# Two transformer layers: attention and gated feed-forward blocks, normalised and residual

A Trainium2 kernel in Tile, and a series of changes to it. Each change is traced through the code, then its result is given.

The kernel keeps all 16 token tiles (two batches of eight) in `x_sb` and runs layer 0 in groups of four tiles: attention within each token, then a feed-forward block whose weights are quantised on the chip. Layer 1's causal attention runs as 16 tasks, one per batch, 512-query group `Q` and key-value head `g`, with projected queries and keys staged in DRAM and reloaded into `q4` and `k4` tiles. For each step `prob_step` issues one key tile's scores and exponentials, `value_step` follows one step later, `scores_up_to` runs the maxima of later tasks ahead, and `due` holds projections and output parts for fixed steps. The written order is kept on PE and Pool by `manual_schedule`, while data dependencies and the slot counts of each tag order the rest. A last phase computes the layer 1 feed-forward block and stores the result.

## The inputs

The reference program's inputs, by name, type and shape:

~~~text
L0_attn_x: float32 [2, 1024, 512]
L0_attn_Wq: float32 [512, 512]
L0_attn_bq: float32 [512]
L0_attn_Wkv: float32 [512, 128]
L0_attn_bkv: float32 [128]
L0_ffn_w1: float32 [1408, 512]
L0_ffn_w2: float32 [1408, 512]
L0_ffn_w3: float32 [512, 1408]
L1_attn_q_w: float32 [512, 512]
L1_attn_kv_w: float32 [256, 512]
L1_attn_c_w: float32 [512, 512]
L1_ffn_w_gate: float32 [512, 2048]
L1_ffn_w_up: float32 [512, 2048]
L1_ffn_w_down: float32 [2048, 512]
~~~

## The kernel

This version passes the check below. Parts that the changes do not touch are left out, as marked.

~~~python
import math
from contextlib import ExitStack
import concourse.bass as bass
import concourse.tile as tile
from concourse import mybir
from concourse.masks import make_causal_mask, make_identity
from concourse._compat import with_exitstack
F32 = mybir.dt.float32
BF16 = mybir.dt.bfloat16
F32R = mybir.dt.float32r
I32 = mybir.dt.int32
AF = mybir.ActivationFunctionType
ALU = mybir.AluOpType
AX = mybir.AxisListType
PSUM = bass.MemoryType.PSUM
P = 128
GT = 4
EPS_LN = 1e-5
@with_exitstack
def two_layer_sandwich(
    ctx: ExitStack,
    tc: tile.TileContext,
# ... lines 23 to 41 left out
):
    nc = tc.nc
    B, T, D = x.shape
    NT = B * T // P
    NG = NT // GT
    TB = T // P
    DC = D // P
    GW = GT * P
    H0 = f0_w1.shape[1]
    HC = H0 // P
    NS = f1_wd.shape[0]
    FF = NS * 4 * P
    xf = x.flatten_outer_dims().rearrange("(t p) d -> p t d", p=P)
    of = out.flatten_outer_dims().rearrange("(t p) d -> p t d", p=P)
    keep = ctx.enter_context(tc.tile_pool(name="keep", bufs=1))
    ps = ctx.enter_context(tc.tile_pool(name="ps", bufs=4, space=PSUM))
    n_o, n_ring = [0], [0]
    def ps_a(name):
        return ps.tile([P, 512], F32, tag="a", name=name)
    def ps_v(name):
        return ps.tile([P, 512], F32, tag="v", name=name, bufs=1)
    def ps_o(name):
        n_o[0] += 1
        if n_o[0] % 4 == 0:
            return ps_v(name)
        return ps.tile([P, 512], F32, tag="o", name=name, bufs=3)
    def ring(name, dtype=F32, shape=(P, 512)):
        n_ring[0] += 1
        if (n_ring[0] - 1) % 7 % 2:
            return ps.tile(list(shape), dtype, tag="o", name=name, bufs=3)
        return ps.tile(list(shape), dtype, tag="a", name=name)
    def ring8(name):
        n_ring[0] += 1
        k = (n_ring[0] - 1) % 8
        if k == 7:
            return ps_v(name)
        if k % 2:
            return ps.tile([P, 512], F32, tag="o", name=name, bufs=3)
        return ps_a(name)
    bank = [ps_a]
    ident = keep.tile([P, P], F32, tag="ident", name="ident")
    make_identity(nc, ident)
    ones = keep.tile([P, P], F32, tag="ones", name="ones")
    nc.gpsimd.memset(ones, 1.0)
    eps_t = keep.tile([P, 1], F32, tag="eps", name="eps_t")
    nc.gpsimd.memset(eps_t, EPS_LN)
    warm = keep.tile([P, 1], F32, tag="warm", name="warm")
    nc.scalar.activation(warm, eps_t, AF.Sqrt)
    x_sb = keep.tile([P, NT, D], F32, tag="x", name="x_sb")
    aw_stack, l0_stack, p0_stack = ExitStack(), ExitStack(), ExitStack()
    p0 = p0_stack.enter_context(tc.tile_pool(name="p0", bufs=1, side="right"))
    w0 = l0_stack.enter_context(tc.tile_pool(name="w0", bufs=1))
    s0 = l0_stack.enter_context(tc.tile_pool(name="s0", bufs=2))
    wq0 = p0.tile([P, DC, D], F32, tag="wq0", name="wq0")
    nc.scalar.dma_start(out=wq0, in_=a0_wq.rearrange("(c p) f -> p c f", p=P))
    wkv0 = p0.tile([P, DC, P], F32, tag="wkv0", name="wkv0")
    nc.scalar.dma_start(out=wkv0, in_=a0_wkv.rearrange("(c p) f -> p c f", p=P))
    w1 = w0.tile([P, DC, H0], F32R, tag="w1", name="w1")
    w2 = w0.tile([P, DC, H0], F32R, tag="w2", name="w2")
    w3 = w0.tile([P, HC, D], F32R, tag="w3", name="w3")
    def big(name, dtype):
        return s0.tile([P, DC * H0], dtype, tag="raw", name=name)
    def load_x(t0, t1):
        for t in range(t0, t1):
            nc.sync.dma_start(out=x_sb[:, t, :], in_=xf[:, t, :])
# ... lines 107 to 117 left out
    bias = p0.tile([64, D + P], F32R, tag="bias", name="bias")
    ones_r = p0.tile([64, P], F32R, tag="ones_r", name="ones_r")
    braw = s0.tile([P, 2 * GW], F32, tag="hl", name="braw", bufs=4)[:64, : D + P]
    bhi = s0.tile([P, 2 * GW], F32R, tag="hl", name="bhi", bufs=4)[:64, : D + P]
# ... lines 122 to 133 left out
    def ln_stats(pool, srcs, name, roots=True):
        n = len(srcs)
        st = pool.tile([P, n, 6], F32, tag=f"st{n}", name=f"st_{name}")
        mv = pool.tile([P, n, 2], F32, tag=f"mv{n}", name=f"mv_{name}", bufs=4)
        rs = pool.tile([P, n], F32, tag=f"rs{n}", name=f"rs_{name}", bufs=4)
# ... lines 139 to 146 left out
    def inverse_root(pool, mv, n, name, rs=None):
        if rs is None:
            rs = pool.tile([P, n], F32, tag=f"rs{n}", name=f"rs_{name}", bufs=4)
        v = pool.tile([P, 2, n], F32, tag=f"nv{n}", name=f"nv_{name}", bufs=1)
        y = pool.tile([P, n], I32, tag=f"ny{n}", name=f"ny_{name}", bufs=1)
# ... lines 152 to 160 left out
    def ln_apply(dst, src, mv, rs, k):
        nc.vector.tensor_scalar(
            dst, src, mv[:, k, 0:1], rs[:, k : k + 1], ALU.subtract, ALU.mult
        )
    def minus_mean(pool, mv, rs, n):
        nb = pool.tile([P, n], F32, tag=f"nb{n}", name=f"nb{n}", bufs=4)
        nc.vector.scalar_tensor_tensor(nb, mv[:, :, 0], -1.0, rs, ALU.mult, ALU.mult)
        return nb
    def transpose4(src, pt):
        for c in range(4):
            nc.tensor.transpose(pt[:, c * P : (c + 1) * P], src[:, c * P : (c + 1) * P], ident)
    def ln_residual(pool, src, t, name):
        mv, rs = ln_stats(pool, [src], name)
        tmp = pool.tile([P, D], F32, tag="tmp", name=f"tmp_{name}")
        ln_apply(tmp, src, mv, rs, 0)
        nc.gpsimd.tensor_tensor(x_sb[:, t, :], x_sb[:, t, :], tmp, ALU.add)
    NGRP, HPG, HD = 4, 8, 16
    NA = NGRP * HPG
    full = [P, NGRP, HPG, HD]
    ln0, scs, kvs = {}, {}, {}
    def l0_stats(g, ks=range(GT)):
        srcs = [x_sb[:, GT * g + k, :] for k in ks]
        mv, rs = ln_stats(s0, srcs, f"a0_{g}_{ks[0]}")
        for n, k in enumerate(ks):
            ln0[GT * g + k] = (mv, rs, n)
    xTs = {}
    def l0_pre(t):
        xn = s0.tile([P, D], F32, tag="xn", name=f"xna_{t}")
        ln_apply(xn, x_sb[:, t, :], *ln0.pop(t))
        pt = ps_o(f"pt_a0_{t}")
        transpose4(xn, pt)
        xTs[t] = p0.tile([P, DC, P], F32, tag="xT", name=f"xT_{t}", bufs=2)
        nc.scalar.copy(xTs[t].rearrange("p c t -> p (c t)"), pt)
    def l0_post(t):
        xT = xTs.pop(t)
        pq, pkv = ps_a(f"pq0_{t}"), ps_a(f"pkv0_{t}")
        for pa, c0, n, w in ((pq, 0, D, wq0), (pkv, D, P, wkv0)):
            for c in range(DC):
                nc.tensor.matmul(pa[:, :n], xT[:, c, :], w[:, c, :], start=(c == 0), stop=False)
            nc.tensor.matmul(pa[:, :n], ones_r, bias[:, c0 : c0 + n], start=False, stop=True)
        kv = p0.tile([P, NGRP, 2, HD], F32, tag="kv", name=f"kv_{t}", bufs=NT - GT)
        nc.scalar.copy(kv.rearrange("p g s d -> p (g s d)"), pkv[:, :P])
        qk = p0.tile([P, NGRP, HPG, HD], F32, tag="qk", name=f"qk_{t}", bufs=2)
        nc.vector.tensor_tensor(
            qk, pq.rearrange("p (g h d) -> p g h d", g=NGRP, h=HPG),
            kv[:, :, 0, :].unsqueeze(2).to_broadcast(full), ALU.mult,
        )
        g, k = divmod(t, GT)
        if k == 0:
            scs[g] = p0.tile([P, GT * NA, 1], F32, tag="sc", name=f"sc_{g}", bufs=NG)
        nc.vector.tensor_reduce(
            scs[g][:, k * NA : (k + 1) * NA, 0], qk.rearrange("p g h d -> p (g h) d"),
            AX.X, ALU.add,
        )
        kvs[t] = kv
    def l0_softmax(g):
        sc = scs.pop(g)
        mx = p0.tile([P, GT * NA], F32, tag="mx", name=f"mx_{g}", bufs=1)
        nc.vector.tensor_reduce(mx, sc, AX.X, ALU.max)
        at = p0.tile([P, GT * NA, 1], F32, tag="at", name=f"at_{g}", bufs=1)
        nc.vector.tensor_tensor(at, sc, mx.unsqueeze(2), ALU.subtract)
        nc.scalar.activation(at, at, AF.Exp, scale=1.0 / math.sqrt(HD))
        sm = p0.tile([P, GT * NA], F32, tag="mx", name=f"sm_{g}", bufs=1)
# ... lines 224 to 227 left out
    def l0_values(g, at):
        x = Half()
        x.ao = []
        for k in range(GT):
            ao = p0.tile([P, D], F32, tag="ao", name=f"ao_{g}_{k}", bufs=GT)
# ... lines 233 to 242 left out
    def l0_add(g, x):
        for k in range(GT):
            ln_apply(x.ao[k], x.ao[k], x.mv, x.rs, k)
            xt = x_sb[:, GT * g + k, :]
            nc.gpsimd.tensor_tensor(xt, xt, x.ao[k], ALU.add)
    class Half:
        pass
    NQC = H0
    def junk_tile(name):
        return s0.tile([P, 2, GW], F32, tag="hl", name=name, bufs=4).rearrange("p s t -> p (s t)").bitcast(BF16)
    def quant_sums(raw, name):
        part = s0.tile([P, DC], F32, tag="part", name=f"part_{name}")
        for c in range(DC):
            nc.scalar.activation(
                junk_tile(f"abs_{name}_{c}")[:, :NQC], raw[:, c * NQC : (c + 1) * NQC], AF.Abs,
                accum_out=part[:, c : c + 1],
            )
        return part
    def quant_limits(part, name, pt):
        nc.tensor.matmul(pt[:, :DC], ones, part, start=True, stop=True)
        tot = s0.tile([P, 1], F32, tag="tot", name=f"tot_{name}")
        nc.vector.tensor_reduce(tot, pt[:, :DC], AX.X, ALU.add)
        th = s0.tile([P, 2], F32, tag="th", name=f"th_{name}", bufs=3)
        half = 0.5 / (P * DC * NQC)
        nc.vector.tensor_scalar(th[:, 0:1], tot, half, 0.5e-8, ALU.mult, ALU.add)
        nc.vector.tensor_scalar(th[:, 1:2], th[:, 0:1], -1.0, None, ALU.mult)
        return th
# ... lines 270 to 277 left out
    def l0_xT_stats(g):
        x = Half()
        x.g = g
        x.mv, x.rs = ln_stats(s0, [x_sb[:, GT * g + k, :] for k in range(GT)], f"f0_{g}")
        x.T = big(f"xTg_{g}", F32R)[:, : 2 * DC * GW].rearrange("p (s c t) -> p s c t", s=2, c=DC)
        x.n = {}
        return x
    def l0_xT_norm(x, k):
        x.n[k] = s0.tile([P, D], F32, tag="xn", name=f"xnf_{x.g}_{k}")
        ln_apply(x.n[k], x_sb[:, GT * x.g + k, :], x.mv, x.rs, k)
    def l0_xT(x, ks, pts):
        for k, pt in zip(ks, pts):
            transpose4(x.n.pop(k), pt)
        for k, pt in zip(ks, pts):
            src = pt.rearrange("p (c t) -> p c t", c=DC)
            cols = slice(k * P, (k + 1) * P)
            nc.scalar.copy(x.T[:, 0, :, cols], src)
            nc.vector.tensor_tensor(
                x.T[:, 1, :, cols], src, x.T[:, 0, :, cols].bitcast(F32), ALU.subtract
            )
    def l0_hidden(g, hc, xT):
        cols = slice(hc * P, (hc + 1) * P)
        p1, p2 = ps_a(f"ph1_{g}_{hc}"), ps_a(f"ph2_{g}_{hc}")
        for pa, wt in ((p1, w1), (p2, w2)):
            for c in range(DC):
                for s in range(2):
                    nc.tensor.matmul(
                        pa, wt[:, c, cols], xT[:, s, c, :],
                        start=(c == 0 and s == 0), stop=(c == DC - 1 and s == 1),
                    )
        h = s0.tile([P, GW], F32, tag="h", name=f"h0_{g}_{hc}")
        nc.scalar.activation(h, p1, AF.Sigmoid)
        nc.vector.tensor_tensor(h, h, p2, ALU.mult)
        hl = s0.tile([P, 2, GW], F32R, tag="hl", name=f"hl0_{g}_{hc}", bufs=4)
# ... lines 312 to 315 left out
    def l0_out(g, hc, hl):
        if hc == 0:
            pos0[g] = [ps_o(f"po0_{g}_{k}") for k in range(GT)]
        for k in range(GT):
            for s in range(2):
                nc.tensor.matmul(
                    pos0[g][k], hl[:, s, k * P : (k + 1) * P], w3[:, hc, :],
                    start=(hc == 0 and s == 0), stop=(hc == HC - 1 and s == 1),
                )
        if hc == HC - 1:
            po = pos0.pop(g)
            last = g == NG - 1
            pool = aw if last else s0
            mv, rs = ln_stats(pool, po, f"f0o_{g}")
            if last:
                nb = minus_mean(aw, mv, rs, GT)
            for k in range(GT):
                tmp = pool.tile([P, D], F32, tag="xn", name=f"tmp_{g}_{k}", bufs=2)
                if last and k % 2:
                    nc.scalar.activation(
                        tmp, po[k], AF.Identity, scale=rs[:, k : k + 1], bias=nb[:, k : k + 1]
                    )
                else:
                    ln_apply(tmp, po[k], mv, rs, k)
                xt = x_sb[:, GT * g + k, :]
                nc.gpsimd.tensor_tensor(xt, xt, tmp, ALU.add)
    NU = FF // (2 * P)
    HW = GW // 2
    dw = ctx.enter_context(tc.tile_pool(name="dw", bufs=2 * NU, space=bass.MemoryType.DRAM))
    kept, kept_down, pieces = {}, {}, []
    def left_piece(pool, tag, bufs, n, i):
        w = pool.tile([P, 8, 2, P], F32, tag=tag, name=f"wl_{n}_{i}", bufs=bufs)
# ... lines 348 to 350 left out
        kept[n, i] = dw.tile([P, 4, 2, P], F32, tag="kept", name=f"kept_{n}_{i}")
# ... lines 352 to 356 left out
    def right_piece(pool, tag, bufs, S, j):
        w = pool.tile([P, 8, HW], F32, tag=tag, name=f"wr_{S}_{j}", bufs=bufs)
# ... lines 359 to 361 left out
        if j == 0:
            kept_down[S] = dw.tile([P, 4, 2, HW], F32, tag="keptd", name=f"keptd_{S}", bufs=NS)
# ... lines 364 to 371 left out
    def begin_piece(pool, tag, bufs):
        f, a, b = pieces.pop(0)
        begun.append(f(pool, tag, bufs, a, b))
    def end_piece(k=None):
        if begun:
            to, w, ops = begun[0]
            for op in ops if k is None else ops[k : k + 1]:
                nc.gpsimd.tensor_tensor(*op)
            if k is None or k == 3:
                nc.gpsimd.dma_start(out=to, in_=w[:, 3:7])
                begun.pop(0)
    NH, NKV, DK = 16, 4, 32
    REP = NH // NKV
    QK = D + NKV * DK
    NQ = T // GW
    dq = ctx.enter_context(
        tc.tile_pool(name="dq", bufs=B * NQ, space=bass.MemoryType.DRAM)
    )
    def transposed(src, pt, n=4):
        for c in range(n):
            nc.tensor.transpose(pt[:, c * P : (c + 1) * P], src[:, c * P : (c + 1) * P], ident)
# ... lines 393 to 396 left out
    def a1_start(b):
        st = Batch()
        st.b = b
        st.d, st.k, st.v = {}, {}, {}
        st.ln = {}
        st.oT = {}
        return st
    done = {}
    batches = {}
    def batch(b):
        if b not in batches:
            batches[b] = a1_start(b)
        return batches[b]
    def a1_stats(st, G):
        tiles = [x_sb[:, st.b * TB + G * GT + k, :] for k in range(GT)]
        mv, rs = ln_stats(aw, tiles, f"a1_{st.b}_{G}", roots=False)
        st.ln[G] = mv, rs, minus_mean(aw, mv, rs, GT)
    waiting_adds = []
    hold_adds = [False]
    def soon(f):
        if hold_adds[0]:
            waiting_adds.append(f)
        else:
            f()
    def flush():
        while waiting_adds:
            waiting_adds.pop(0)()
    def project_parts(st, i, on_act=False):
# ... lines 425 to 428 left out
        def first():
            if ig == 0:
                st.d[G] = dq.tile([2, P, NKV + 1, GW], F32, tag="dq", name=f"dq_{nm}")
                pool = aw if st.b == 0 else s1
                st.v[G] = pool.tile([P, GT, NKV * DK], F32, tag="v", name=f"v_{nm}", bufs=NQ)
                if G not in st.ln:
                    a1_stats(st, G)
            mv, rs, nb = st.ln[G]
            xn = aw.tile([P, D], F32, tag="xn", name=f"xn1_{nm}", bufs=2)
            if on_act:
                nc.scalar.activation(
                    xn, x_sb[:, st.b * TB + i, :], AF.Identity, scale=rs[:, ig : ig + 1],
                    bias=nb[:, ig : ig + 1],
                )
            else:
                ln_apply(xn, x_sb[:, st.b * TB + i, :], mv, rs, ig)
            pt = bank[0](f"pxt_{nm}")
            transposed(xn, pt)
            h.xT = aw.tile([P, DC, P], F32, tag="xT", name=f"xT1_{nm}", bufs=2)
            nc.scalar.copy(h.xT.rearrange("p c t -> p (c t)"), pt)
        def second():
# ... lines 450 to 455 left out
            for c in range(DC):
# ... lines 457 to 459 left out
                )
            nc.scalar.copy(st.v[G][:, ig, :], pkv[:, NKV * DK : 2 * NKV * DK])
            h.ra = aw.tile([P, NH + NKV, DK], F32, tag="ra", name=f"ra_{nm}", bufs=2)
            rbs = [
                aw.tile([P, NKV, DK], F32, tag="rbk", name=f"rbk_{nm}"),
                aw.tile([P, D], F32, tag="xn", name=f"rbq_{nm}", bufs=2)
                .rearrange("p (h f) -> p h f", f=DK),
            ]
            for h0, n, ps_qk, ct, sit, rb_h in (
                (NH, NKV, pkv, cos_t, sin_t, rbs[0]), (0, NH, pq, cosq_t, sinq_t, rbs[1])
            ):
                src = ps_qk[:, : n * DK].rearrange("p (h f) -> p h f", f=DK)
# ... lines 472 to 482 left out
        def third():
# ... lines 484 to 488 left out
            hi, lo = [
                aw.tile([P, NKV + 1, P], F32R, tag=f"hl{n}", name=f"hl{n}_{nm}") for n in range(2)
            ]
            for pt, c0, c1 in ((pk, NKV, NKV + 1), (pq, 0, NKV)):
                src = pt[:, : (c1 - c0) * P].rearrange("p (c t) -> p c t", t=P)
                nc.scalar.copy(hi[:, c0:c1, :], src)
# ... lines 495 to 498 left out
                nc.sync.dma_start(out=st.d[G][n, :, :, cols], in_=half.bitcast(F32))
        return [first, second, third]
    with tc.manual_schedule(engines={mybir.EngineType.PE, mybir.EngineType.Pool}):
        with tc.manual_schedule(engines={mybir.EngineType.DVE}):
            for k in range(GT):
                l0_stats(0, range(k, k + 1))
                if k < 2:
                    l0_pre(k)
        l0_post(0)
        part1 = quant_sums(raw1, "w1")
        th1 = quant_limits(part1, "w1", ps_o("psum_w1"))
        l0_pre(2)
        l0_post(1)
        l0_stats(1)
        l0_pre(3)
        quant_apply(w1, raw1, th1, 0)
        l0_post(2)
        l0_pre(4)
        quant_apply(w1, raw1, th1, 1)
        part2 = quant_sums(raw2, "w2")
        l0_post(3)
        l0_pre(5)
        quant_apply(w1, raw1, th1, 2)
        l0_post(4)
        th2 = quant_limits(part2, "w2", ps_o("psum_w2"))
        l0_stats(2)
        l0_pre(6)
        quant_apply(w1, raw1, th1, 3)
        raw3 = load_w(f0_w3, "w3")
        l0_post(5)
        l0_pre(7)
        at = l0_softmax(0)
        l0_post(6)
        l0_pre(8)
        ao = l0_values(0, at)
        l0_post(7)
        l0_pre(9)
        l0_add(0, ao)
        l0_post(8)
        l0_pre(10)
        l0_stats(3)
        l0_post(9)
        l0_pre(11)
        quant_apply(w2, raw2, th2, 0)
        l0_post(10)
        xs = l0_xT_stats(0)
        l0_pre(12)
        quant_apply(w2, raw2, th2, 1)
        l0_post(11)
        l0_pre(13)
        quant_apply(w2, raw2, th2, 2)
        l0_post(12)
        l0_pre(14)
        quant_apply(w2, raw2, th2, 3)
        part3 = quant_sums(raw3, "w3")
        l0_post(13)
        l0_pre(15)
        l0_xT_norm(xs, 0)
        l0_xT_norm(xs, 1)
# ... lines 558 to 565 left out
        def outs(n):
            for _ in range(n):
                l0_out(*pend.pop(0))
        for g in range(NG):
            nxt = None
            for hc in range(HC):
                pend.append((g, hc, l0_hidden(g, hc, xs.T)))
                if g == 0 and hc == 0:
                    for c in range(DC):
                        quant_apply(w3, raw3, th3, c)
                if g == NG - 1 and hc == HC - 1:
                    parts[GT][1]()
                    parts[GT + 1][0]()
                    parts[GT + 1][1]()
                    parts[GT + 2][0]()
                if hc == HC - 1:
                    outs(2)
                elif hc != 2 and (g > 0 or hc > 2):
                    outs(1)
                if g + 1 < NG:
                    if hc == 2:
                        at = l0_softmax(g + 1)
# ... lines 588 to 597 left out
                        l0_xT(nxt, ks, [ps_a(f"pt_f{g + 1}_{k}") for k in ks])
                else:
                    if hc == 0:
                        parts = [project_parts(batch(0), i, on_act=i > GT + 1) for i in range(TB)]
                    if 1 <= hc <= 2 * GT:
                        if hc % 2:
                            parts[hc // 2][0]()
                            if hc > 1:
                                parts[hc // 2 - 1][2]()
                        else:
                            parts[hc // 2 - 1][1]()
                    elif hc == 2 * GT + 1:
                        parts[GT - 1][2]()
                        done[0] = GT
                        parts[GT][0]()
                step = HC * g + hc
                if step <= HC * (NG - 2) + 3:
                    if step % 3 == 2:
                        end_piece()
                    elif step % 3 == 0 and step < HC * (NG - 2) + 2:
                        begin_piece(p0, "wq0", 1)
                if g == NG - 2 and hc == 4:
                    p0_stack.close()
                    aw = aw_stack.enter_context(tc.tile_pool(name="aw", bufs=1, side="right"))
                    wq1 = aw.tile([P, DC, D], F32, tag="wq1", name="wq1")
                    wkv1 = aw.tile([P, DC, 256], F32, tag="wkv1", name="wkv1")
                    nc.sync.dma_start(out=wq1, in_=a1_wq.rearrange("(c p) f -> p c f", p=P))
                    nc.sync.dma_start(out=wkv1, in_=a1_wkv.rearrange("(c p) f -> p c f", p=P))
                    cos_t = aw.tile([P, TB, 32], F32, tag="cos", name="cos_t")
                    sin_t = aw.tile([P, TB, 32], F32, tag="sin", name="sin_t")
                    nc.sync.dma_start(out=cos_t, in_=rope_cos.rearrange("(t p) f -> p t f", p=P))
                    nc.sync.dma_start(out=sin_t, in_=rope_sin.rearrange("(t p) f -> p t f", p=P))
                    cosq_t = aw.tile([P, TB, 32], F32, tag="cosq", name="cosq_t")
                    sinq_t = aw.tile([P, TB, 32], F32, tag="sinq", name="sinq_t")
                    nc.sync.dma_start(out=cosq_t, in_=ropeq_cos.rearrange("(t p) f -> p t f", p=P))
                    nc.sync.dma_start(out=sinq_t, in_=ropeq_sin.rearrange("(t p) f -> p t f", p=P))
                if g == NG - 2 and hc in (5, 9):
                    a1_stats(batch(0), hc // 9)
            xs = nxt
        outs(len(pend))
    l0_stack.close()
    at_stack = ExitStack()
    wc_pool = at_stack.enter_context(tc.tile_pool(name="wc", bufs=1))
    s1 = at_stack.enter_context(tc.tile_pool(name="s1", bufs=2))
    wc1 = wc_pool.tile([P, DC, D], F32, tag="wc1", name="wc1")
    nc.sync.dma_start(out=wc1, in_=a1_wc.rearrange("(c p) f -> p c f", p=P))
    identb = wc_pool.tile([P, P], BF16, tag="identb", name="identb")
    nc.vector.tensor_copy(identb, ident)
    cmaskb = wc_pool.tile([P, P], BF16, tag="cmaskb", name="cmaskb")
    cmask = s1.tile([P, D], F32, tag="xn", name="cmask", bufs=1)[:, :P]
    make_causal_mask(nc, cmask, mask_val=-3.0e38)
    nc.vector.tensor_copy(cmaskb, cmask)
    onesb = wc_pool.tile([P, P], BF16, tag="onesb", name="onesb")
    nc.gpsimd.memset(onesb, 1.0)
    pms = []
    for k in range(2):
        pm = wc_pool.tile([P, GT, REP, DK], BF16, tag=f"pm{k}", name=f"pm{k}")
# ... lines 655 to 657 left out
    def in_pieces(m, name):
# ... lines 659 to 661 left out
        r1 = s1.tile([P, GT, REP], F32, tag="r1", name=f"r1_{name}")
# ... lines 663 to 667 left out
    def pieces_T(pm, name):
        pt = ring(f"pmt_{name}", BF16, (P, GT, P))
        for ii in range(GT):
            nc.tensor.transpose(pt[:, ii, :], pm[:, ii, :, :].rearrange("p r f -> p (r f)"), identb)
        mT = s1.tile([P, GW], BF16, tag="mT", name=f"mT_{name}")
        nc.scalar.copy(mT, pt.rearrange("p i t -> p (i t)"))
        return mT
    def load_q(tk):
        tk.q = s1.tile([P, REP, GW], F32, tag="q4", name=f"q4_{tk.nm}", bufs=4)
        src = tk.st.d[tk.Q][:, :, tk.g, :].rearrange("s (r d) t -> s d r t", r=REP)
        for blk in range(4):
            nc.sync.dma_start(out=tk.q[blk * DK : (blk + 1) * DK], in_=src[blk % 2])
    def load_k(st, G):
        st.k[G] = s1.tile([P, NKV, GW], F32, tag="k4", name=f"k4_{st.b}_{G}", bufs=3)
        src = st.d[G][:, :, NKV, :].rearrange("s (g d) t -> s d g t", g=NKV)
        for blk in range(4):
            nc.sync.dma_start(out=st.k[G][blk * DK : (blk + 1) * DK], in_=src[blk // 2])
    def score_step(tk, ii, ch, heads):
        st, g, i = tk.st, tk.g, GT * tk.Q + ii
        k0 = ch * GW
        k1 = min(k0 + GW, (i + 1) * P)
        w = k1 - k0
        for r in heads:
# ... lines 691 to 703 left out
            junk = s1.tile(
                [P, GW], BF16, tag="junk", name=f"junk_{tk.nm}_{ii}_{ch}_{r}", bufs=3
            )
            nc.scalar.activation(
# ... lines 708 to 710 left out
    def minus_log(v, m, name):
        def tmp(tag, dtype=F32):
            return s1.tile([P, GT, REP], dtype, tag=tag, name=f"{tag}_{name}", bufs=1)
# ... lines 714 to 734 left out
    def shifts(tk):
        m, sm = tk.mx[:, :, :, 0], tk.sm[:, :, :, 0]
        if tk.Q > 0:
            n = tk.Q + 1
            m = s1.tile([P, GT, REP], F32, tag="mfin", name=f"mfin_{tk.nm}")
            nc.vector.tensor_reduce(m, tk.mx[:, :, :, :n], AX.X, ALU.min)
            d = s1.tile([P, GT, REP, n], F32, tag="md", name=f"md_{tk.nm}")
# ... lines 742 to 746 left out
            sm = s1.tile([P, GT, REP], F32, tag="sfin", name=f"sfin_{tk.nm}")
            nc.vector.tensor_reduce(sm, d, AX.X, ALU.add)
        tk.pm = in_pieces(minus_log(sm, m, tk.nm), tk.nm)
    def maxima_T(tk):
        tk.mT = pieces_T(tk.pm, tk.nm)
    def prob_step(tk, j):
        st, g = tk.st, tk.g
        jj = j - GT * tk.Q
        c0 = max(jj, 0) * P
        pas = [ring(f"pst_{tk.nm}_{j}_{r}") for r in range(REP)]
        for r in range(REP):
            nc.tensor.matmul(
                pas[r][:, c0:],
                st.k[j // GT].bitcast(F32R)[:, g, (j % GT) * P : (j % GT + 1) * P],
                tk.q.bitcast(F32R)[:, r, c0:], start=True, stop=False,
            )
        for r in range(REP):
            rows = slice(DK * r, DK * r + DK)
            nc.tensor.matmul(
                pas[r][:, c0:], onesb[rows, :], tk.mT[rows, c0:], start=False, stop=True
            )
        for pr in range(2):
            p = s1.tile([P, 2, GW], F32, tag="pT", name=f"pT_{tk.nm}_{j}_{pr}", bufs=4)
            for e in range(2):
                nc.scalar.activation(p[:, e, c0:], pas[2 * pr + e][:, c0:], AF.Exp)
            if jj >= 0:
                nc.gpsimd.affine_select(
                    out=p[:, :, c0 : c0 + P], in_=p[:, :, c0 : c0 + P],
                    compare_op=ALU.is_ge, fill=0.0, base=0,
                    pattern=[[0, 2], [1, P]], channel_multiplier=-1,
                )
            tk.pT[j, pr] = p
    def value_step(tk, j):
        st, g = tk.st, tk.g
        c0 = max(j - GT * tk.Q, 0) * P
        last = GT * tk.Q + GT - 1
        if j == 0:
            tk.po = ps_v(f"po_{tk.nm}")
        for r in range(REP):
            nc.tensor.matmul(
                tk.po[DK * r : DK * r + DK, c0:], st.v[j // GT][:, j % GT, g * DK : (g + 1) * DK],
                tk.pT[j, r // 2][:, r % 2, c0:], start=(j == 0), stop=(j == last),
            )
        del tk.pT[j, 0], tk.pT[j, 1]
        if j == last:
            if g == 0:
                st.oT[tk.Q] = s1.tile([P, NKV, GW], F32, tag="oT", name=f"oT_{tk.nm}", bufs=1)
            nc.vector.tensor_copy(st.oT[tk.Q][:, g, :], tk.po)
    def output_parts(st, Q):
        def part(ii):
            nm = f"{st.b}_{Q}_{ii}"
            py = ring(f"py_{nm}")
            for c in range(DC):
                nc.tensor.matmul(
                    py, st.oT[Q][:, c, ii * P : (ii + 1) * P], wc1[:, c, :],
                    start=(c == 0), stop=(c == DC - 1),
                )
            mv, rs = ln_stats(s1, [py], f"y_{nm}", roots=False)
            xt = x_sb[:, st.b * TB + GT * Q + ii, :]
            tmp = s1.tile([P, D], F32, tag="xn", name=f"tmpy_{nm}", bufs=1)
            ln_apply(tmp, py, mv, rs, 0)
            soon(lambda: nc.gpsimd.tensor_tensor(xt, xt, tmp, ALU.add))
        return [lambda ii=ii: part(ii) for ii in range(GT)]
    tw = aw_stack.enter_context(tc.tile_pool(name="tw", bufs=1, side="right"))
    tasks = []
    for b in range(B):
        for Q in range(NQ):
            for g in range(NKV):
                tk = Task()
                tk.b, tk.Q, tk.g, tk.n, tk.nm = b, Q, g, len(tasks), f"{b}_{Q}_{g}"
                tk.pT = {}
                tasks.append(tk)
    due = {}
    def later(step, parts, apart=1):
        for k, f in enumerate(parts):
            due.setdefault(step + k * apart, []).append(f)
    w1a = None
    derived = {}
    def load_unit(n):
        derived[n] = []
        for i, src in enumerate((f1_wg, f1_wu)):
            pool = w1b if n % 3 == 2 else w1a
            w = pool.tile(
                [P, 7, 2, P], F32, tag="w7", name=f"w7_{n}_{i}", bufs=2 if n % 3 == 2 else 4
            )
            nc.sync.dma_start(
# ... lines 833 to 844 left out
    loaded = [0]
    def finish(b, i):
        done[b] = i + 1
    def load_upto(n):
        while loaded[0] < min(n, len(tasks)):
            tk = tasks[loaded[0]]
            tk.st = batch(tk.b)
            if done.get(tk.b, 0) < GT * (tk.Q + 1):
                return
            if tk.g == 0:
                load_k(tk.st, tk.Q)
            load_q(tk)
            loaded[0] += 1
    with tc.manual_schedule(engines={mybir.EngineType.PE, mybir.EngineType.Pool}):
# ... lines 859 to 869 left out
        def scores_up_to(n, step, between=lambda: None):
            nonlocal pos
            while pos < min(n, len(s_steps)):
                tk, ii, ch = s_steps[pos]
                if ii == 0 and ch == 0:
                    load_upto(tk.n + 2)
                    assert loaded[0] > tk.n
                    tk.mx = s1.tile([P, GT, REP, NQ], F32, tag="mxs", name=f"mxs_{tk.nm}", bufs=3)
                    tk.sm = s1.tile([P, GT, REP, NQ], F32, tag="sms", name=f"sms_{tk.nm}", bufs=3)
                score_step(tk, ii, ch, range(0, 2))
                between()
                score_step(tk, ii, ch, range(2, REP))
                pos += 1
                if pos == s_end[tk.n]:
                    shifts(tk)
                    later(first[tk.n] - 1, [lambda tk=tk: maxima_T(tk)])
        RATE = 4.0 / 3.0
        def wanted(step):
            return max(
                math.ceil(
                    s_end[tk.n]
                    - RATE * max(0, first[tk.n] - min(5, 3 + tk.n // 2) - step)
                )
                for tk in tasks
            )
        load_upto(2)
        parts[GT][2]()
        finish(0, GT)
        parts[GT + 2][1]()
        parts[GT + 1][2]()
        finish(0, GT + 1)
        bank[0] = ring
        parts[GT + 3][0]()
        scores_up_to(1, -2)
        parts[GT + 3][1]()
        parts[GT + 2][2]()
        finish(0, GT + 2)
        scores_up_to(2, -2)
        parts[GT + 3][2]()
        finish(0, GT + 3)
        scores_up_to(s_end[0], -2)
        scores_up_to(wanted(-1), -1)
        for f in due.pop(-1):
            f()
        n1 = first[NQ * NKV]
        begins = [(1, i, 4 + i * (n1 - 20) // TB) for i in range(TB)]
        for b, i, at in begins:
            hold = []
            def begin(b=b, i=i, hold=hold):
                hold.extend(project_parts(batch(b), i))
                hold[0]()
            def end(b=b, i=i, hold=hold):
                hold[2]()
                finish(b, i)
            later(at, [begin, lambda hold=hold: hold[1](), flush, end])
        for k in range(len(pieces)):
            later(2 + 4 * k, [lambda: begin_piece(tw, "w8", 2)])
            for i in range(4):
                later(4 + 4 * k + i, [lambda i=i: end_piece(i)])
        assert 4 * len(pieces) + 8 <= len(t_steps) - 3 * GT * NQ
        f1_first = Task()
        def f1_begin():
            nonlocal w1a
            aw_stack.close()
            w1a = ctx.enter_context(tc.tile_pool(name="w1a", bufs=1, side="right"))
            load_unit(0)
            load_unit(1)
            f1_first.xT = w1a.tile([P, DC, GW], F32, tag="xT", name="xTg1_0")
            f1_first.xd = w1a.tile([P, 3, 2, HW], F32, tag="xd", name="xdg1_0")
            f1_first.mv, f1_first.rs = ln_stats(s1, [x_sb[:, k, :] for k in range(GT)], "f1_0", roots=False)
        def f1_tile(k):
            xn = s1.tile([P, D], F32, tag="xn", name=f"xnf1_{k}", bufs=1)
# ... lines 942 to 948 left out
            if k == GT - 1:
                f1_first.B = sides(f1_first.xT, f1_first.xd)
        later(len(t_steps) - 3 * GT * NQ, [f1_begin])
        for k in range(GT):
            later(len(t_steps) - GT * NQ + k, [lambda k=k: f1_tile(k)])
        prev = []
        def values(step):
            if len(prev) < 2 and step < len(t_steps):
                return
            ptk, pj = prev.pop(0)
            value_step(ptk, pj)
            if pj == GT * ptk.Q + GT - 1 and ptk.g == NKV - 1:
                later(step + 1, output_parts(ptk.st, ptk.Q))
        for step, (tk, j) in enumerate(t_steps):
            hold_adds[0] = True
            prob_step(tk, j)
            flush()
            prev.append((tk, j))
            waiting = [lambda: values(step)]
            def between():
                while waiting:
                    waiting.pop()()
            scores_up_to(wanted(step), step, between)
            between()
            for f in due.pop(step, []):
                f()
        values(len(t_steps))
        while due:
            step = min(due)
            flush()
            for f in due.pop(step):
                f()
        flush()
    at_stack.close()
    w1b = ctx.enter_context(tc.tile_pool(name="w1b", bufs=1))
    s2 = ctx.enter_context(tc.tile_pool(name="s2", bufs=2))
    down = {}
    def load_down(g, S):
        w = w1b.tile([P, 7, 2, HW], F32, tag="wd7", name=f"wd7_{g}_{S}", bufs=2)
        nc.sync.dma_start(
            out=w[:, 0:3].rearrange("p b j d -> p (b j d)"), in_=f1_wd[S][:, : 3 * D]
        )
        nc.sync.dma_start(out=w[:, 3:7], in_=kept_down[S])
        down[g, S] = [w[:, k] for k in range(7)]
    chain, slots = [], [0]
    last = [None]
    def fill(items, n=6):
        chain.extend(items)
        slots[0] = n
    def choose(all=False):
        share = sum(w for w, _ in chain) / max(1, slots[0])
        slots[0] -= 1
        while chain and (all or share > 0.2):
            w, f = chain.pop(0)
            f()
            share -= w
    def product(p, a, b, first=False):
        for c in range(2):
            nc.tensor.matmul(
                p, a[:, c, :], b[:, c, :], start=(first and c == 0), stop=(c == 1),
                skip_group_check=not first,
            )
    def add(d, p):
        nc.vector.tensor_tensor(d, d, p, ALU.add)
    def f1_unit(u, nm, B, w, h, ab, then):
        b11, b21, b22, t1, t2, t3, t4 = B
        gate = w1a.tile([P, 2, GW], F32, tag="gate", name=f"gate_{nm}", bufs=2)
        p5 = w1a.tile([P, 2, HW], F32, tag="p5", name=f"p5_{nm}", bufs=1)
# ... lines 1017 to 1020 left out
        banks = {
            n: [ring8(f"p{n}1_{nm}_{i}")[:, :HW] for i in "gu"]
            for n in ("acb" if prior else "bca")
        }
        pa, pb, pc = banks["a"], banks["b"], banks["c"]
        for i in range(2):
# ... lines 1027 to 1029 left out
            nc.scalar.copy(p5[:, i, :], pc[i])
            if i == 0 and prior:
                prior.sigmoid()
        if prior:
# ... lines 1034 to 1055 left out
        def multiply():
            nc.vector.tensor_tensor(gate, gate, au, ALU.mult)
            nc.vector.tensor_tensor(hu, hu, gate, ALU.mult)
        def size():
            nc.scalar.activation(au, hu, AF.Abs)
            if u == 1:
                fill(then(choice(nm, h, ab)))
        me.multiply, me.size = multiply, size
    def f1_hidden(g, S, B, then):
        pool = w1a if S == 0 else s2
        h = pool.tile([P, 4, GW], F32, tag=f"h{S}", name=f"h1_{g}_{S}", bufs=1)
        ab = s2.tile([P, 4, GW], F32, tag="ab", name=f"ab_{g}_{S}", bufs=1)
        for u in range(2):
            n = NU * g + 2 * S + u
            if n + 2 < NU * NG:
                load_unit(n + 2)
            if S < 2 and u == 1:
                load_down(g, S)
            f1_unit(u, f"{g}_{S}_{u}", B, derived.pop(n), h, ab, then)
        return h
    def choice(nm, h, ab):
        ops = []
        def op2(us, *a):
            ops.append((us, lambda: nc.vector.tensor_tensor(*a)))
        g1 = s2.tile([P, 3, GW], BF16, tag="g1", name=f"g1_{nm}", bufs=1)
        g2 = s2.tile([P, 2, GW], BF16, tag="g2", name=f"g2_{nm}", bufs=1)
        g3 = s2.tile([P, GW], BF16, tag="g3", name=f"g3_{nm}", bufs=1)
# ... lines 1083 to 1085 left out
        sa = s2.tile([P, 2, GW], BF16, tag="sa", name=f"sa_{nm}", bufs=1)
        sb = s2.tile([P, 2, GW], BF16, tag="sb", name=f"sb_{nm}", bufs=1)
# ... lines 1088 to 1102 left out
    def token_sums(g, S, h):
        x = s2.tile([P, 3, 2, HW], F32, tag="hx", name=f"hx_{g}_{S}")
# ... lines 1105 to 1113 left out
    def run(items):
        for _, f in items:
            f()
    def f1_down(g, S, k, acc):
# ... lines 1118 to 1120 left out
        for m, (a, b) in enumerate(pairs):
            for j in range(2):
                start = S == 0 and j == 0 and m % 2 == 0
                nc.tensor.matmul(
                    acc[m // 2][:, m % 2 * HW : (m % 2 + 1) * HW],
                    a[:, j, k * P : (k + 1) * P], b[:, j, :],
                    start=start, stop=True, skip_group_check=not start,
                )
    def f1_collect(nm, acc):
        o = s2.tile([P, 2, GW], F32, tag="xo", name=f"o_{nm}")
        p15 = s2.tile([P, 2, HW], F32, tag="p15", name=f"p15_{nm}", bufs=1)
        e = s2.tile([P, 2, HW], F32, tag="e", name=f"e_{nm}", bufs=1)
        two = [P, 2, HW]
        def halves(t):
            return t.rearrange("p (i d) -> p i d", i=2)
# ... lines 1136 to 1145 left out
        def last_part():
            nc.vector.tensor_tensor(o[:, 1, :HW], acc[3][:, :HW], e[:, 1, :], ALU.add)
        return o, last_part
    def norm_items(srcs, nm, use):
        n = len(srcs)
        st = s2.tile([P, n, 6], F32, tag=f"st{n}", name=f"st_{nm}")
        mv = s2.tile([P, n, 2], F32, tag=f"mv{n}", name=f"mv_{nm}", bufs=4)
        def one(k):
            nc.vector.bn_stats(out=st[:, k, :], in_=srcs[k])
            nc.vector.bn_aggr(out=mv[:, k, :], in_=st[:, k, :])
# ... lines 1156 to 1158 left out
    def f1_store(g, k, collected, late, final):
        o, finish_o = collected
        def add_x(i, mv, rs):
            t = GT * g + k + 2 * i
            ln_apply(o[:, i, :], o[:, i, :], mv, rs, i)
            nc.gpsimd.tensor_tensor(x_sb[:, t, :], x_sb[:, t, :], o[:, i, :], ALU.add)
            nc.gpsimd.dma_start(out=of[:, t, :], in_=x_sb[:, t, :])
        def use(mv, rs):
            for i in range(2):
                add_x(i, mv, rs)
        if final:
            for i in range(2):
                t = GT * g + k + 2 * i
                mv, rs = ln_stats(s2, [o[:, i, :]], f"f1_{g}_{k}_{i}")
                if i == 0:
# ... lines 1174 to 1178 left out
                    eng, queue = nc.gpsimd, nc.gpsimd
                else:
                    ln_apply(o[:, 1, :], o[:, 1, :], mv, rs, 0)
                    eng, queue = nc.vector, nc.sync
# ... lines 1183 to 1187 left out
        if late:
            fill(items, 4)
        elif g == NG - 1:
            use(*ln_stats(s2, [o[:, i, :] for i in range(2)], f"f1_{g}_{k}"))
        else:
            run(items)
    def f1_norm(g):
        tiles = [x_sb[:, GT * g + k, :] for k in range(GT)]
        pairs = [
            s2.tile([P, 2, D], F32, tag="xo", name=f"xnf1_{g}_{k}") for k in range(GT // 2)
# ... lines 1198 to 1200 left out
        def use(mv, rs):
            got.extend((rs, minus_mean(s2, mv, rs, GT)))
        def scale(k):
            rs, nb = got
            nc.scalar.activation(
                xns[k], tiles[k], AF.Identity, scale=rs[:, k : k + 1], bias=nb[:, k : k + 1]
            )
# ... lines 1208 to 1210 left out
    def f1_xT(g, xns):
        xT = w1a.tile([P, DC, GW], F32, tag="xT", name=f"xTg1_{g}")
        xd = w1a.tile([P, 3, 2, HW], F32, tag="xd", name=f"xdg1_{g}")
# ... lines 1214 to 1220 left out
    B = f1_first.B
    E = mybir.EngineType
    with tc.manual_schedule(engines={E.PE, E.Activation, E.DVE, E.SP, E.Pool}):
        for g in range(NG):
# ... lines 1225 to 1248 left out
            if more:
                B = sides(xT, xd)
# ... lines 1251 to 1266 left out
):
# ... lines 1268 to 1270 left out
    def lay(a):
        return np.ascontiguousarray(a)
    def hidden_columns(w):
        w = np.asarray(w)
        d, f = w.shape
        return lay(w.reshape(d, f // 512, 128, 4).transpose(0, 1, 3, 2).reshape(d, f))
    def units(w):
        v = hidden_columns(w).reshape(2, 2, 128, 4, 2, 2, 128)
        v = v.transpose(3, 5, 2, 4, 0, 1, 6)
        b = [v[:, :, :, i, k] for i, k in ((0, 0), (0, 1), (1, 1), (1, 0))]
        return lay(np.stack(b, axis=3).reshape(8, 128, 1024))
    def down(w):
        v = np.asarray(w).reshape(4, 128, 2, 2, 2, 256)
        b = [v[:, :, i, :, k] for i, k in ((0, 0), (1, 0), (1, 1), (0, 1))]
        return lay(np.stack(b, axis=2).reshape(4, 128, 2048))
# ... lines 1286 to 1313 left out
    for name, a in ins.items():
        arrays[f"in_{name}"] = a
        args.append(
            nc.dram_tensor(f"in_{name}", a.shape, mybir.dt.from_np(a.dtype), kind="ExternalInput").ap()
        )
    shape = tuple(np.shape(L0_attn_x))
    args.append(nc.dram_tensor("out", shape, F32, kind="ExternalOutput").ap())
# ... lines 1321 to 1325 left out
~~~

## The check

Each version is built for the chip and then run in the instruction-level simulator with its race detector on. The run must end, and the outputs must be finite and agree with the reference within bounds. A version can fail by a data race (a PSUM bank conflict among them), a semaphore race, a deadlock, NaN or inf, wrong values, a read of memory that it has not written, or a refusal by the build. The simulator fills memory that was never written with NaN and refuses most reads of bytes that still belong to an earlier tile. Tile gives a tile its slot at its first write; tiles of one tag take their slots in the order in which the code first writes them, while other ready work may be reordered; a deadlock over slots is found when the kernel is built.

## Change 1, to the kernel above

~~~diff
--- before.py
+++ after.py
@@ -499,11 +499,10 @@
                 nc.sync.dma_start(out=st.d[G][n, :, :, cols], in_=half.bitcast(F32))
         return [first, second, third]
     with tc.manual_schedule(engines={mybir.EngineType.PE, mybir.EngineType.Pool}):
-        with tc.manual_schedule(engines={mybir.EngineType.DVE}):
-            for k in range(GT):
-                l0_stats(0, range(k, k + 1))
-                if k < 2:
-                    l0_pre(k)
+        l0_stats(0, range(1))
+        l0_pre(0)
+        l0_stats(0, range(1, GT))
+        l0_pre(1)
         l0_post(0)
         part1 = quant_sums(raw1, "w1")
         th1 = quant_limits(part1, "w1", ps_o("psum_w1"))
@@ -598,6 +597,8 @@
                         l0_xT(nxt, ks, [ps_a(f"pt_f{g + 1}_{k}") for k in ks])
                 else:
                     if hc == 0:
+                        for G in range(NQ):
+                            a1_stats(batch(0), G)
                         parts = [project_parts(batch(0), i, on_act=i > GT + 1) for i in range(TB)]
                     if 1 <= hc <= 2 * GT:
                         if hc % 2:
@@ -631,8 +632,6 @@
                     sinq_t = aw.tile([P, TB, 32], F32, tag="sinq", name="sinq_t")
                     nc.sync.dma_start(out=cosq_t, in_=ropeq_cos.rearrange("(t p) f -> p t f", p=P))
                     nc.sync.dma_start(out=sinq_t, in_=ropeq_sin.rearrange("(t p) f -> p t f", p=P))
-                if g == NG - 2 and hc in (5, 9):
-                    a1_stats(batch(0), hc // 9)
             xs = nxt
         outs(len(pend))
     l0_stack.close()
@@ -678,7 +677,7 @@
         for blk in range(4):
             nc.sync.dma_start(out=tk.q[blk * DK : (blk + 1) * DK], in_=src[blk % 2])
     def load_k(st, G):
-        st.k[G] = s1.tile([P, NKV, GW], F32, tag="k4", name=f"k4_{st.b}_{G}", bufs=3)
+        st.k[G] = s1.tile([P, NKV, GW], F32, tag="k4", name=f"k4_{st.b}_{G}", bufs=4)
         src = st.d[G][:, :, NKV, :].rearrange("s (g d) t -> s d g t", g=NKV)
         for blk in range(4):
             nc.sync.dma_start(out=st.k[G][blk * DK : (blk + 1) * DK], in_=src[blk // 2])
@@ -810,7 +809,7 @@
     tw = aw_stack.enter_context(tc.tile_pool(name="tw", bufs=1, side="right"))
     tasks = []
     for b in range(B):
-        for Q in range(NQ):
+        for Q in range(NQ) if b == 0 else reversed(range(NQ)):
             for g in range(NKV):
                 tk = Task()
                 tk.b, tk.Q, tk.g, tk.n, tk.nm = b, Q, g, len(tasks), f"{b}_{Q}_{g}"
@@ -851,8 +850,9 @@
             tk.st = batch(tk.b)
             if done.get(tk.b, 0) < GT * (tk.Q + 1):
                 return
-            if tk.g == 0:
-                load_k(tk.st, tk.Q)
+            for G in range(tk.Q + 1):
+                if G not in tk.st.k:
+                    load_k(tk.st, G)
             load_q(tk)
             loaded[0] += 1
     with tc.manual_schedule(engines={mybir.EngineType.PE, mybir.EngineType.Pool}):
@@ -893,15 +893,15 @@
                 for tk in tasks
             )
         load_upto(2)
-        parts[GT][2]()
-        finish(0, GT)
+        for i in (GT, GT + 1):
+            parts[i][2]()
+            finish(0, i)
+        parts[GT + 2][0]()
         parts[GT + 2][1]()
-        parts[GT + 1][2]()
-        finish(0, GT + 1)
         bank[0] = ring
         parts[GT + 3][0]()
+        parts[GT + 3][1]()
         scores_up_to(1, -2)
-        parts[GT + 3][1]()
         parts[GT + 2][2]()
         finish(0, GT + 2)
         scores_up_to(2, -2)
@@ -912,7 +912,7 @@
         for f in due.pop(-1):
             f()
         n1 = first[NQ * NKV]
-        begins = [(1, i, 4 + i * (n1 - 20) // TB) for i in range(TB)]
+        begins = [(1, i, 1+2*i) for i in range(TB)]
         for b, i, at in begins:
             hold = []
             def begin(b=b, i=i, hold=hold):
@@ -958,7 +958,7 @@
             ptk, pj = prev.pop(0)
             value_step(ptk, pj)
             if pj == GT * ptk.Q + GT - 1 and ptk.g == NKV - 1:
-                later(step + 1, output_parts(ptk.st, ptk.Q))
+                later(step + 1, output_parts(ptk.st, ptk.Q), 1)
         for step, (tk, j) in enumerate(t_steps):
             hold_adds[0] = True
             prob_step(tk, j)
~~~

The change regroups the opening statistics, moves `a1_stats`, reorders the projection prologue, starts batch 1's projections sooner, reverses its `Q` order, loads every missing `k4` tile and gives that tag four buffers. Two things are to be checked: whether `parts[GT + 2][1]` reads a complete `h.xT` after `parts[GT + 2][0]` is called twice, and whether each `k4` tile gets a slot before `score_step` reads it.

`first` makes `h.xT` from tag `xT` with two buffers and fills it with one `nc.scalar.copy`. The extra call binds `h.xT` to a new tile before `parts[GT + 2][1]()`, so `second` depends on the later copy alone. The `xT` tiles come in the order tile 5, tile 6, tile 6 again, tile 7. The third takes the slot of tile 5, whose reader `parts[GT + 1][1]` is already written. The fourth takes the slot of the abandoned copy, which has a writer and no reader. `h.xT` is complete when it is read.

Two batches with `NQ` = 2 give four `k4` tiles. `if G not in tk.st.k` loads each once, and four buffers mean that no load waits for a reader. Batch 1 now starts at `Q` = 1, and `load_upto` asks for eight finished tiles. The eighth has `at` = 15 and its `end` at step 18, while `wanted` first passes 48 score steps at step 38. `assert loaded[0] > tk.n` therefore holds, and each load stands before its first `score_step`. The single `oT` slot is safe too: the parts of batch 1's `Q` = 1 are due at steps 81 to 84, and PE needs the `po` that waits for the next `oT` copy, for task 13, only at step 85.

Verdict: it passes the check.

Result: the version passed the check.

## Change 2, on top of change 1

~~~diff
--- before.py
+++ after.py
@@ -576,7 +576,6 @@
                     parts[GT][1]()
                     parts[GT + 1][0]()
                     parts[GT + 1][1]()
-                    parts[GT + 2][0]()
                 if hc == HC - 1:
                     outs(2)
                 elif hc != 2 and (g > 0 or hc > 2):
@@ -677,7 +676,7 @@
         for blk in range(4):
             nc.sync.dma_start(out=tk.q[blk * DK : (blk + 1) * DK], in_=src[blk % 2])
     def load_k(st, G):
-        st.k[G] = s1.tile([P, NKV, GW], F32, tag="k4", name=f"k4_{st.b}_{G}", bufs=4)
+        st.k[G] = s1.tile([P, NKV, GW], F32, tag="k4", name=f"k4_{st.b}_{G}", bufs=3)
         src = st.d[G][:, :, NKV, :].rearrange("s (g d) t -> s d g t", g=NKV)
         for blk in range(4):
             nc.sync.dma_start(out=st.k[G][blk * DK : (blk + 1) * DK], in_=src[blk // 2])
@@ -789,7 +788,7 @@
         del tk.pT[j, 0], tk.pT[j, 1]
         if j == last:
             if g == 0:
-                st.oT[tk.Q] = s1.tile([P, NKV, GW], F32, tag="oT", name=f"oT_{tk.nm}", bufs=1)
+                st.oT[tk.Q] = s1.tile([P, NKV, GW], F32, tag="oT", name=f"oT_{tk.nm}", bufs=2)
             nc.vector.tensor_copy(st.oT[tk.Q][:, g, :], tk.po)
     def output_parts(st, Q):
         def part(ii):
@@ -809,7 +808,7 @@
     tw = aw_stack.enter_context(tc.tile_pool(name="tw", bufs=1, side="right"))
     tasks = []
     for b in range(B):
-        for Q in range(NQ) if b == 0 else reversed(range(NQ)):
+        for Q in range(NQ):
             for g in range(NKV):
                 tk = Task()
                 tk.b, tk.Q, tk.g, tk.n, tk.nm = b, Q, g, len(tasks), f"{b}_{Q}_{g}"
@@ -850,9 +849,8 @@
             tk.st = batch(tk.b)
             if done.get(tk.b, 0) < GT * (tk.Q + 1):
                 return
-            for G in range(tk.Q + 1):
-                if G not in tk.st.k:
-                    load_k(tk.st, G)
+            if tk.g == 0:
+                load_k(tk.st, tk.Q)
             load_q(tk)
             loaded[0] += 1
     with tc.manual_schedule(engines={mybir.EngineType.PE, mybir.EngineType.Pool}):
@@ -912,7 +910,7 @@
         for f in due.pop(-1):
             f()
         n1 = first[NQ * NKV]
-        begins = [(1, i, 1+2*i) for i in range(TB)]
+        begins = [(1, i, 4 + i * (n1 - 20) // TB) for i in range(TB)]
         for b, i, at in begins:
             hold = []
             def begin(b=b, i=i, hold=hold):
@@ -958,7 +956,7 @@
             ptk, pj = prev.pop(0)
             value_step(ptk, pj)
             if pj == GT * ptk.Q + GT - 1 and ptk.g == NKV - 1:
-                later(step + 1, output_parts(ptk.st, ptk.Q), 1)
+                later(step + 1, output_parts(ptk.st, ptk.Q), 2)
         for step, (tk, j) in enumerate(t_steps):
             hold_adds[0] = True
             prob_step(tk, j)
~~~

The change restores ascending `Q`, per-`Q` `load_k` and the earlier `begins` spacing, sets `k4` to three buffers and `oT` to two, spaces output parts two steps apart, and drops one `parts[GT + 2][0]` call. Two things are to be checked: whether three `k4` slots suffice for the loads in this order, and whether each new `oT` gets a slot while earlier output parts are pending.

`if tk.g == 0:` with ascending `Q` loads four `k4` tiles in the order (0,0), (0,1), (1,0), (1,1). The first three fill the three slots, and the fourth needs that of (0,0). A task takes 4 steps at `Q` = 0 and 8 at `Q` = 1, so the last reads of (0,0), by `prob_step` of task 7 with `j // GT` = 0, are at steps 40 to 43. Tasks 8 to 11 have `Q` = 0 and need only (1,0). Task 12 follows 64 score steps, and 72 - 4/3 * (59 - step) first passes 64 at step 54. On PE the old tile's last reader precedes the new tile's first reader, so three slots suffice.

A value step runs one step after its `prob_step`. Output parts of (0,0) are due at 17, 19, 21 and 23, and those of (0,1) at 49, 51, 53 and 55. Batch 1's first `oT` is made at step 52 and takes the slot of (0,0), free since 23. Its second is made at step 72 and takes the slot of (0,1), free since 55.

Verdict: it passes the check.

Result: the version passed the check.

## Change 3, on top of change 1

~~~diff
--- before.py
+++ after.py
@@ -893,15 +893,15 @@
                 for tk in tasks
             )
         load_upto(2)
-        for i in (GT, GT + 1):
-            parts[i][2]()
-            finish(0, i)
-        parts[GT + 2][0]()
+        parts[GT][2]()
+        finish(0, GT)
         parts[GT + 2][1]()
+        parts[GT + 1][2]()
+        finish(0, GT + 1)
         bank[0] = ring
         parts[GT + 3][0]()
+        scores_up_to(1, -2)
         parts[GT + 3][1]()
-        scores_up_to(1, -2)
         parts[GT + 2][2]()
         finish(0, GT + 2)
         scores_up_to(2, -2)
@@ -958,7 +958,7 @@
             ptk, pj = prev.pop(0)
             value_step(ptk, pj)
             if pj == GT * ptk.Q + GT - 1 and ptk.g == NKV - 1:
-                later(step + 1, output_parts(ptk.st, ptk.Q), 1)
+                later(step + 1, output_parts(ptk.st, ptk.Q), 2)
         for step, (tk, j) in enumerate(t_steps):
             hold_adds[0] = True
             prob_step(tk, j)
~~~

The change returns the projection prologue to its earlier order, leaving one call of `parts[GT + 2][0]`, and spaces the output parts two steps apart instead of one. Two things are to be checked: whether `parts[GT + 2][0]` has filled `h.xT` before `parts[GT + 2][1]` reads it, and whether the single `oT` slot is released before anything ahead of its remaining readers on PE needs the next `oT`.

`parts[GT + 2][0]()` is written once, in the last `hc` of the last group, and `parts[GT + 2][1]()` comes after it. The matmuls of `second` depend on the `nc.scalar.copy` into `h.xT`. The next `xT`, that of tile 7, comes later and takes the slot of tile 5, whose reader is earlier. This place holds.

Batch 1 runs `Q` = 1 first, so task 11 ends with step 79 and its last value step runs at 80. Its four output parts are due at 81, 83, 85 and 87, and all read the one `oT`. Task 12 has four steps, 80 to 83, so its last `value_step`, at step 84, copies `tk.po` into a new `oT`. That copy needs the slot that the parts of 85 and 87 still read.

At step 85 `between()` comes before `due.pop(step, [])`. `value_step` of task 13 takes `ps_v`, one buffer, still held by task 12's `po` until the copy runs. PE keeps the written order, so its matmul waits for the copy, the copy for the parts, and the parts stand behind that matmul: a deadlock.

Verdict: it deadlocks.

Result: the version deadlocked.

~~~text
DeadlockException: Deadlock detected!
Tile oT_1_0_0_8743 (needed by I-8744, InstTensorCopy from kernel.py::793) is waiting for a slot of tag 'oT' of pool 's1' (bufs=1); all of that tag's slots are held by oT_1_1_0_7202.
Tile po_1_0_1_8779 (needed by I-8780, InstMatmult from kernel.py::785) is waiting for a slot of tag 'v' of pool 'ps' (bufs=1); all of that tag's slots are held by po_1_0_0_8494.
If the tiles on a line above must be live at the same time, raise bufs= for their tag or give some of them another tag.
  line 1321, in kernel: with tile.TileContext(nc) as tc:
~~~

## Change 4, on top of change 2

~~~diff
--- before.py
+++ after.py
@@ -576,6 +576,7 @@
                     parts[GT][1]()
                     parts[GT + 1][0]()
                     parts[GT + 1][1]()
+                    parts[GT + 2][0]()
                 if hc == HC - 1:
                     outs(2)
                 elif hc != 2 and (g > 0 or hc > 2):
@@ -808,7 +809,7 @@
     tw = aw_stack.enter_context(tc.tile_pool(name="tw", bufs=1, side="right"))
     tasks = []
     for b in range(B):
-        for Q in range(NQ):
+        for Q in range(NQ) if b == 0 else reversed(range(NQ)):
             for g in range(NKV):
                 tk = Task()
                 tk.b, tk.Q, tk.g, tk.n, tk.nm = b, Q, g, len(tasks), f"{b}_{Q}_{g}"
@@ -849,8 +850,9 @@
             tk.st = batch(tk.b)
             if done.get(tk.b, 0) < GT * (tk.Q + 1):
                 return
-            if tk.g == 0:
-                load_k(tk.st, tk.Q)
+            for G in range(tk.Q + 1):
+                if G not in tk.st.k:
+                    load_k(tk.st, G)
             load_q(tk)
             loaded[0] += 1
     with tc.manual_schedule(engines={mybir.EngineType.PE, mybir.EngineType.Pool}):
@@ -891,15 +893,15 @@
                 for tk in tasks
             )
         load_upto(2)
-        for i in (GT, GT + 1):
-            parts[i][2]()
-            finish(0, i)
-        parts[GT + 2][0]()
+        parts[GT][2]()
+        finish(0, GT)
         parts[GT + 2][1]()
+        parts[GT + 1][2]()
+        finish(0, GT + 1)
         bank[0] = ring
         parts[GT + 3][0]()
+        scores_up_to(1, -2)
         parts[GT + 3][1]()
-        scores_up_to(1, -2)
         parts[GT + 2][2]()
         finish(0, GT + 2)
         scores_up_to(2, -2)
~~~

The change reverses batch 1's `Q` order, makes `load_upto` load every missing `k4` tile, and restores the earlier prologue order with `parts[GT + 2][0]` back in the last group. Two things are to be checked: whether two `oT` slots cover output parts spaced two steps apart in this order, and whether a `k4` slot among three is free before batch 1's first `score_step` calls need it.

Tag `oT` has two buffers. Parts of (0,0) are due at steps 17 to 23 and those of (0,1) at 49 to 55. With `Q` reversed, batch 1's `Q` = 1 tile is made at step 56 in the slot of (0,0), and its `Q` = 0 tile at step 84 in that of (0,1). Both slots are free by then, so this place holds.

Task 8 now has `Q` = 1, and `for G in range(tk.Q + 1):` loads (1,0) and (1,1) together. The three `k4` slots go to (0,0), (0,1) and (1,0), so (1,1) waits for an older tile. Tile (0,0) is read by `prob_step` of task 7 through step 43, and (0,1) through step 47.

Task 8 has `first` = 48 and score steps 49 to 56. `wanted(41)` is at least 56 - 4/3 * 2, rounded up to 54, so six of the eight are issued by step 41. Only four are chunk 0, so some read (1,1). On PE they stand ahead of steps 42 and 43. The scores wait for the load, the load for a slot, and the slot for `prob_step` calls behind the scores: a deadlock.

Verdict: it deadlocks.

Result: the version deadlocked.

~~~text
DeadlockException: Deadlock detected!
Tile k4_1_1_6087 (needed by I-6088, InstDMACopy from kernel.py::683) is waiting for a slot of tag 'k4' of pool 's1' (bufs=3); all of that tag's slots are held by k4_0_0_3006, k4_0_1_3612, k4_1_0_6082.
Tile wr_1_0_6367 (needed by I-6368, InstDMACopy from kernel.py::359) is waiting for a slot of tag 'w8' of pool 'tw' (bufs=2); all of that tag's slots are held by wr_0_0_5928, wr_0_1_6153.
Tile q4_1_1_2_6521 (needed by I-6522, InstDMACopy from kernel.py::678) is waiting for a slot of tag 'q4' of pool 's1' (bufs=4); all of that tag's slots are held by q4_0_1_2_4424, q4_0_1_3_5079, q4_1_1_0_6092, q4_1_1_1_6097.
If the tiles on a line above must be live at the same time, raise bufs= for their tag or give some of them another tag.
  line 1321, in kernel: with tile.TileContext(nc) as tc:
~~~

## Change 5, on top of change 1

~~~diff
--- before.py
+++ after.py
@@ -893,15 +893,15 @@
                 for tk in tasks
             )
         load_upto(2)
-        for i in (GT, GT + 1):
-            parts[i][2]()
-            finish(0, i)
-        parts[GT + 2][0]()
+        parts[GT][2]()
+        finish(0, GT)
         parts[GT + 2][1]()
+        parts[GT + 1][2]()
+        finish(0, GT + 1)
         bank[0] = ring
         parts[GT + 3][0]()
+        scores_up_to(1, -2)
         parts[GT + 3][1]()
-        scores_up_to(1, -2)
         parts[GT + 2][2]()
         finish(0, GT + 2)
         scores_up_to(2, -2)
@@ -958,7 +958,7 @@
             ptk, pj = prev.pop(0)
             value_step(ptk, pj)
             if pj == GT * ptk.Q + GT - 1 and ptk.g == NKV - 1:
-                later(step + 1, output_parts(ptk.st, ptk.Q), 1)
+                later(step + 1, output_parts(ptk.st, ptk.Q))
         for step, (tk, j) in enumerate(t_steps):
             hold_adds[0] = True
             prob_step(tk, j)
~~~

The change returns the projection prologue to its earlier order, with one call of `parts[GT + 2][0]`, and leaves the spacing of output parts to the default of `later`. Two things are to be checked: whether each projection's `xT` and `ra` tiles stay valid until their last reader in this order, and whether the output parts release the single `oT` slot in time for the next `Q`.

Each first part makes an `xT` and the matching second part reads it. For tiles 4 to 7 every second part is written before the next first part, so two slots hold at most one live `xT`. `h.ra`, two buffers, is made in `second` and kept on `h` for `third`. Tile 6's `ra` follows `parts[GT][2]()`, and tile 7's follows `parts[GT + 1][2]()`, so at most two are live. In batch 1 tile i has its second part at step 2 + 2i and its `end` at 4 + 2i. In that step's list `end` was appended ahead of the second part of tile i + 1. The tiles stay valid.

`later` defaults to `apart=1`. Task 11's last value step runs at step 80, so its parts are due at 81, 82, 83 and 84. Task 12's last `value_step`, at 84, asks for the next `oT`. The fourth part follows it in the same step and reads the old `oT`, not the new one. The next `ps_v` on PE, task 13's, is at step 85. PE therefore reaches all four parts first, the slot is released, and the copy frees `po`.

Verdict: it passes the check.

Result: the version passed the check.

## Change 6, on top of change 5

~~~diff
--- before.py
+++ after.py
@@ -677,7 +677,7 @@
         for blk in range(4):
             nc.sync.dma_start(out=tk.q[blk * DK : (blk + 1) * DK], in_=src[blk % 2])
     def load_k(st, G):
-        st.k[G] = s1.tile([P, NKV, GW], F32, tag="k4", name=f"k4_{st.b}_{G}", bufs=4)
+        st.k[G] = s1.tile([P, NKV, GW], F32, tag="k4", name=f"k4_{st.b}_{G}", bufs=3)
         src = st.d[G][:, :, NKV, :].rearrange("s (g d) t -> s d g t", g=NKV)
         for blk in range(4):
             nc.sync.dma_start(out=st.k[G][blk * DK : (blk + 1) * DK], in_=src[blk // 2])
@@ -958,7 +958,7 @@
             ptk, pj = prev.pop(0)
             value_step(ptk, pj)
             if pj == GT * ptk.Q + GT - 1 and ptk.g == NKV - 1:
-                later(step + 1, output_parts(ptk.st, ptk.Q))
+                later(step + 1, output_parts(ptk.st, ptk.Q), 2)
         for step, (tk, j) in enumerate(t_steps):
             hold_adds[0] = True
             prob_step(tk, j)
~~~

The change lowers the `k4` tag from four buffers to three and spaces the output parts two steps apart instead of one. Two things are to be checked: whether batch 1's `k4` tiles get their slots before the `score_step` calls that read them, with `prob_step` still reading batch 0's, and whether the single `oT` slot is released before PE must wait on a copy into the next `oT`.

Tag `k4` has three slots, and the loads come as (0,0), (0,1), (1,0), (1,1), the last two together for task 8, which has `Q` = 1. Tile (1,1) needs a slot that (0,0) or (0,1) gives up. `prob_step` of task 7 occupies steps 40 to 47 and reads (0,0) through 43 and (0,1) after that.

Task 8 has `first` = 48 and score steps 49 to 56. `wanted(41)` is at least 56 - 4/3 * 2, rounded up to 54, so six of its eight score steps are written by step 41. Four at most use chunk 0, so the others need (1,1). The Trainium skill page "TensorE: Matmul & The Clock Gate" says matmuls start in program order. The scores wait for the load, the load for a slot, and the slot for the `prob_step` calls of steps 42 and 43, queued behind those scores: a deadlock.

The one `oT` slot is a second fault. Parts due at 85 and 87 still read it when task 13's `ps_v` is needed at 85. PE stops by step 41, so that point is not reached.

Verdict: it deadlocks.

Result: the version deadlocked.

~~~text
DeadlockException: Deadlock detected!
Tile k4_1_1_5667 (needed by I-5668, InstDMACopy from kernel.py::683) is waiting for a slot of tag 'k4' of pool 's1' (bufs=3); all of that tag's slots are held by k4_0_0_3006, k4_0_1_3673, k4_1_0_5662.
Tile wr_1_0_6367 (needed by I-6368, InstDMACopy from kernel.py::359) is waiting for a slot of tag 'w8' of pool 'tw' (bufs=2); all of that tag's slots are held by wr_0_0_5943, wr_0_1_6153.
Tile q4_1_1_2_6521 (needed by I-6522, InstDMACopy from kernel.py::678) is waiting for a slot of tag 'q4' of pool 's1' (bufs=4); all of that tag's slots are held by q4_0_1_2_4601, q4_0_1_3_5208, q4_1_1_0_5672, q4_1_1_1_6097.
If the tiles on a line above must be live at the same time, raise bufs= for their tag or give some of them another tag.
  line 1321, in kernel: with tile.TileContext(nc) as tc:
~~~
